# A change to a kernel

A Trainium2 kernel in Tile. Each change is traced through the code before it is run; then its result is given, and at the end why.

## The kernel

This version passes the check below. Parts that the changes do not touch are left out, as marked.

~~~python
import math
from contextlib import ExitStack
import numpy as np
import concourse.bass as bass
import concourse.bacc as bacc
import concourse.tile as tile
from concourse import mybir
from concourse.bass_utils import run_bass_kernel_spmd
from concourse.masks import make_identity
from concourse._compat import with_exitstack
F32 = mybir.dt.float32
I32 = mybir.dt.int32
U32 = mybir.dt.uint32
F32R = mybir.dt.float32r
BF16 = mybir.dt.bfloat16
AF = mybir.ActivationFunctionType
ALU = mybir.AluOpType
AX = mybir.AxisListType
PSUM = bass.MemoryType.PSUM
P = 128
T = 256
H = 16
D = 8
BT = 4
BLK = BT * P
E0, FF = 8, 512
E1 = 15
HID = 384
GRP = 4
EPS = 1e-5
NEG = -1e30
ROWS = ("b_v0", "b_c", "gamma", "beta", "b_v3", "b_proj", "b_router", "b_r2")
def head_of(m, j):
    return 8 * (m // 2) + 2 * j + m % 2
PERM = np.array([D * head_of(m, j) + d for m in range(4) for j in range(4) for d in range(D)])
def tables(nb):
# ... lines 37 to 46 left out
    which, sign = (p % D) % (D // 2), np.where(p % D < D // 2, f(1), f(-1))
    t["turn"] = (np.cos(ang2).astype(f)[:, which] + np.sin(ang2).astype(f)[:, which] * sign).T
    shift = np.stack([-((inner == 2 * m) | (inner == 2 * m + 1)).astype(f) for m in range(4)], 1)
    own = {"shift": np.repeat(shift[:, :, None], P, 2)}
# ... lines 51 to 59 left out
    own["fixed"] = np.broadcast_to(np.tile(fixed.reshape(1, 1, P), (1, 2, 1)), (P, 2, P))
# ... lines 61 to 63 left out
    t["place"] = p[:, None].astype(f)
    t["tiles"] = np.broadcast_to(np.arange(64, dtype=f), (P, 64))
    t["upper"] = (p[:, None] < p[None, :]).astype(f)
    t["pick8"] = np.broadcast_to(np.arange(E0, 0, -1, dtype=f), (P, E0))
    t["pick15"] = np.broadcast_to(np.arange(E1, 0, -1, dtype=f), (P, E1))
    at, n = {}, 0
    for k, v in t.items():
        at[k] = (n, n + v.shape[1])
        n += v.shape[1]
    return np.ascontiguousarray(np.concatenate(list(t.values()), 1), dtype=f), at, own
@with_exitstack
def four_layers(ctx: ExitStack, tc: tile.TileContext, a: dict, out: bass.AP, at: dict):
    nc = tc.nc
    V, S, G, PE = nc.vector, nc.scalar, nc.gpsimd, nc.tensor
    N = a["x"].shape[0]
    NT = N // P
    NBLK = N // BLK
    CAP = max(math.ceil(N * 2 * 1.25 / E0), 1)
    const = ctx.enter_context(tc.tile_pool(name="const", bufs=1))
    wts = ctx.enter_context(tc.tile_pool(name="wts", bufs=1))
    work = ctx.enter_context(tc.tile_pool(name="work", bufs=2))
    small = ctx.enter_context(tc.tile_pool(name="small", bufs=3))
    ps = ctx.enter_context(tc.tile_pool(name="ps", bufs=1, space=PSUM))
    dram = ctx.enter_context(tc.tile_pool(name="dram", bufs=2, space=bass.MemoryType.DRAM))
    def two_banks(name):
        return ps.tile([P, 2, BLK], F32, tag="s", bufs=3, name=name)
    def one_bank(name):
        return ps.tile([P, BLK], F32, tag="o", bufs=1, name=name)
    def av_bank(name):
        return ps.tile([P, BLK], F32, tag="av", bufs=1, name=name)
    xb = [const.tile([P, BT, P], F32, tag=f"x{i}", name=f"x{i}") for i in range(NBLK)]
    def load_x(i):
        nc.sync.dma_start(
            xb[i], a["x"][i * BLK : (i + 1) * BLK, :].rearrange("(t p) d -> p t d", p=P)
        )
    def load(name, shape=None, src=None, dtype=F32, tag=None):
        src = a[name] if src is None else src
        t = wts.tile(list(shape or src.shape), dtype, tag=tag or name, name=name)
        nc.sync.dma_start(t, src)
        return t
    for i in range(NBLK):
        load_x(i)
    tab = load("tables")
    def c(name):
        return tab[:, at[name][0] : at[name][1]]
    cols = load("cols")
    rows_w = a["rows"].shape[1]
    rows_t = load("rows", (P, rows_w), a["rows"].partition_broadcast(P))
    row = {}
    n = 0
# ... lines 114 to 128 left out
    ident = const.tile([P, P], F32, tag="ident", name="ident")
    make_identity(nc, ident)
    ones = const.tile([P, P], F32, tag="ones", name="ones")
    V.memset(ones, 1.0)
    vaug = []
    for i in range(2):
        t = const.tile([P, BT, H // 2, 48], F32, tag=f"vaug{i}", name=f"vaug{i}")
# ... lines 136 to 140 left out
    for i in range(2):
        t = const.tile([P, 2, P], F32, tag=f"maxs{i}", name=f"maxs{i}")
        nc.sync.dma_start(t, a["fixed"])
        maxs.append(t)
    def rounded(name):
        raw = work.tile(list(a[name].shape), F32, tag="e", bufs=4, name=f"{name}_raw")
        nc.sync.dma_start(raw, a[name])
        t = const.tile(list(a[name].shape), F32R, tag=name, name=name)
        G.tensor_copy(t, raw)
        return t
    shift, shift3, slopes = rounded("shift"), rounded("shift3"), rounded("slopes")
    half = {}
    for name in ("ident", "later", "laterT"):
        src = ident
        if name in a:
            src = work.tile([P, P], F32, tag="e", bufs=4, name=f"{name}_raw")
            nc.sync.dma_start(src, a[name])
        half[name] = const.tile([P, P], BF16, tag=f"{name}16", name=f"{name}16")
        G.tensor_copy(half[name], src)
    def inverse_root(var, n, name):
        def thin(tag, dtype=F32):
            return small.tile([P, n], dtype, tag=tag, bufs=2, name=f"{tag}_{name}")
# ... lines 163 to 166 left out
        for _ in range(3):
# ... lines 168 to 171 left out
        return y
    def normalize(srcs, dst_of, name):
        n = len(srcs) * BT
        mv = small.tile([P, n, 2], F32, tag="mv", name=f"mv_{name}")
        for i, src in enumerate(srcs):
            st = small.tile([P, BT, 6], F32, tag="bnst", name=f"bnst_{name}_{i}")
            for t in range(BT):
                V.bn_stats(st[:, t, :], src[:, t, :])
                V.bn_aggr(mv[:, i * BT + t, :], st[:, t, :])
        rs = inverse_root(mv[:, :, 1], n, name)
        for i, src in enumerate(srcs):
            dst = dst_of(i)
            for t in range(BT):
                k = i * BT + t
                V.tensor_scalar(
                    dst[:, t, :], src[:, t, :], mv[:, k, 0:1], rs[:, k : k + 1], ALU.subtract, ALU.mult
                )
    xn, xT = {}, {}
    def transposed(l, i):
        tr = one_bank(f"trx{l}_{i}_{nc.next_id()}")
        for t in range(BT):
            PE.transpose(tr[:, t * P : (t + 1) * P], xn[l, i][:, t, :], ident)
        tag, bufs = ("xT", 2) if l % 2 == 0 else ("xTo", 2)
        xT[l, i] = work.tile([P, BLK], F32, tag=tag, bufs=bufs, name=f"xT{l}_{i}_{nc.next_id()}")
        S.copy(xT[l, i], tr)
    def pre_norm(l, i):
        tag, bufs = ("xn", NBLK) if l < 3 else ("xno", 1)
        xn[l, i] = work.tile([P, BT, P], F32, tag=tag, bufs=bufs, name=f"xn{l}_{i}")
        normalize([xb[i]], lambda k: xn[l, i], f"{l}_{i}")
        transposed(l, i)
    def route(l, n, ne, k, logits, bias, pick, gates, chosen=None):
        nm = f"{l}_{n}_{nc.next_id()}"
        all_ = work.tile([P, 2, 2 * n * ne], F32, tag="e", bufs=4, name=f"all_{nm}") if l == 0 else None
        def wide(tag):
            if all_ is None:
                return small.tile([P, n, ne], F32, tag=tag, bufs=1, name=f"{tag}_{nm}")
            k = ("lg", "pr", "cur", "sel").index(tag)
            return all_.rearrange("p a (b n e) -> p (a b) n e", b=2, e=ne)[:, k]
        def thin(tag):
            return small.tile([P, n], F32, tag=tag, bufs=2, name=f"{tag}_{nm}")
        def over(x):
            return x.unsqueeze(2).to_broadcast([P, n, ne])
        def along(x):
            return x.unsqueeze(1).to_broadcast([P, n, ne])
        lg = wide("lg")
        if bias is None:
            V.tensor_copy(lg, logits)
        else:
            V.tensor_tensor(lg, logits, along(bias), ALU.add)
        mx = thin("mx")
        V.tensor_reduce(mx, lg, AX.X, ALU.max)
        V.tensor_tensor(lg, lg, over(mx), ALU.subtract)
        S.activation(lg, lg, AF.Exp)
        sm = thin("sm")
        V.tensor_reduce(sm, lg, AX.X, ALU.add)
# ... lines 227 to 231 left out
        for i in range(k):
            mx = thin("mx")
            V.tensor_reduce(mx, cur, AX.X, ALU.max)
            key = wide("lg")
            V.tensor_tensor(key, cur, over(mx), ALU.is_equal)
            V.tensor_tensor(key, key, along(pick), ALU.mult)
            mk = thin("mk")
            V.tensor_reduce(mk, key, AX.X, ALU.max)
            hot = wide("hot") if chosen is None else chosen[i]
            V.tensor_tensor(hot, key, over(mk), ALU.is_equal)
            if i < k - 1:
                nxt = wide("cur") if i == 0 else cur
# ... lines 244 to 251 left out
    def capacity(g):
        def wide(name):
            return work.tile([P, E0, NT], F32, tag="cap", bufs=3, name=name)
        def over(x):
            return x.unsqueeze(2).to_broadcast([P, E0, NT])
        def total(x, name):
            part = small.tile([P, E0], F32, tag="cap_part", name=f"part_{name}")
            V.tensor_reduce(part, x, AX.X, ALU.add)
            tot = one_bank(f"tot_{name}")
            PE.matmul(tot[:, :E0], ones, part, start=True, stop=True)
            return tot[:, :E0]
        thr = const.tile([P, E0], I32, tag="cap_thr", name="cap_thr")
        V.memset(thr, 0)
        cmp = wide("cap_cmp")
        for bit in range(29, -1, -1):
            cand = small.tile([P, E0], I32, tag="cap_cand", name=f"cand{bit}")
# ... lines 268 to 270 left out
            hit = small.tile([P, E0], I32, tag="cap_hit", name=f"hit{bit}")
# ... lines 272 to 275 left out
        above = wide("cap_above")
        V.tensor_tensor(above, g, tf, ALU.is_gt)
        V.tensor_tensor(cmp, g, tf, ALU.is_equal)
        room = const.tile([P, E0], F32, tag="cap_room", name="cap_room")
        V.tensor_scalar(room, total(above, "above"), -1.0, float(CAP), ALU.mult, ALU.add)
        run, _ = ranks(cmp, E0, NT, "cap")
# ... lines 282 to 285 left out
    def ranks(m, ne, n, name):
# ... lines 287 to 290 left out
        keep = work.tile([P, ne, n], F32, tag="pick", bufs=1, name=f"keep_{name}")
        V.memset(keep, 1.0)
        V.memset(keep[:, :, 0:1], 0.0)
        run = work.tile([P, ne, n], F32, tag="rank", bufs=1, name=f"rank_{name}")
        runf = run.rearrange("p e t -> p (e t)")
        V.tensor_tensor_scan(runf, keep.rearrange("p e t -> p (e t)"), sums[:, :w], 0.0, ALU.mult, ALU.add)
        counts = small.tile([P, ne], F32, tag="counts", bufs=2, name=f"counts_{name}")
# ... lines 298 to 303 left out
    def per_choice(hot, x, ne, n, name):
        t = work.tile([P, n, ne], F32, tag="pick", bufs=1, name=f"pick_{name}")
        V.tensor_tensor(t, hot, x.rearrange("p e t -> p t e"), ALU.mult)
        got = small.tile([P, n], F32, tag="picked", bufs=6, name=f"picked_{name}")
        V.tensor_reduce(got, t, AX.X, ALU.add)
        return got
    def indices(n, tag, name, bufs):
        return small.tile([P, n], U32, tag=tag, bufs=bufs, name=name)
    def scatter(rows, idx, l, blks, name):
        for n, i in enumerate(blks):
            for t in range(BT):
                k = n * BT + t
                yield 1.5
                x = G.indirect_dma_start(
                    out=rows[:, :], out_offset=bass.IndirectOffsetOnAxis(ap=idx[:, k : k + 1], axis=0),
                    in_=xn[l, i][:, t, :], in_offset=None, bounds_check=rows.shape[0] - 1, oob_is_err=False,
                )
                tc.add_to_no_dep_group(name, x.ins)
                tc.declare_no_dep(x.ins, group=name, reason="no row is written twice")
    def slots(name, rows, result, at_tile, w, nf, w1s, w2s, bias):
        one = len(w1s) == 1
        xs = work.tile([P, BT, P], F32, tag="xs", bufs=2, name=f"xs_{name}")
        view = lambda d: d[at_tile * P : (at_tile + w) * P, :].rearrange("(t p) d -> p t d", p=P)
        nc.sync.dma_start(xs[:, :w, :], view(rows))
        tr = one_bank(f"trs_{name}")
        for t in range(w):
            PE.transpose(tr[:, t * P : (t + 1) * P], xs[:, t, :], ident)
        xg = work.tile([P, BLK], F32, tag="xg", bufs=2, name=f"xg_{name}")
        S.copy(xg[:, : w * P], tr[:, : w * P])
        yield 0.2 * w
        if one:
            hs = []
            for f in range(0, nf, 2):
# ... lines 337 to 342 left out
                h = work.tile([P, 2, BLK], F32, tag="hT", bufs=3, name=f"h_{name}_{f}")
                S.activation(h[:, :, : w * P], ph[:, :, : w * P], AF.Relu)
                hs.append(h)
                yield 0.45 * w
            part = lambda t, f: hs[f // 2][:, f % 2, t * P : (t + 1) * P]
        else:
            ph = two_banks(f"ph_{name}")
            h = work.tile([P, 2, BLK], F32, tag="hT", bufs=3, name=f"h_{name}")
            at_ = lambda x, c: x[:, c // BT, c % BT * P : (c % BT + 1) * P]
            for t in range(w):
                for f in range(nf):
                    PE.matmul(
                        at_(ph, t * nf + f), w1s[t][:, f * P : (f + 1) * P], xg[:, t * P : (t + 1) * P],
                        start=True, stop=True,
                    )
            for t in range(w):
                for f in range(nf):
                    S.activation(at_(h, t * nf + f), at_(ph, t * nf + f), AF.Relu, bias=bias[t][:, f : f + 1])
            yield 0.25 * w * nf
            part = lambda t, f: at_(h, t * nf + f)
        po = one_bank(f"po_{name}")
        for t in range(w):
# ... lines 365 to 369 left out
        ys = work.tile([P, BT, P], F32, tag="ys", bufs=2, name=f"ys_{name}")
        S.copy(ys[:, :w, :].rearrange("p t d -> p (t d)"), po[:, : w * P])
        nc.sync.dma_start(view(result), ys[:, :w, :])
        yield 0.22 * w * nf
    def combine(i, result, choices, name):
        for t in range(BT):
            for k, (idx, gate) in enumerate(choices(t)):
                y = work.tile([P, P], F32, tag="yg", bufs=4, name=f"yg_{name}_{t}{k}")
                G.indirect_dma_start(
                    out=y, out_offset=None, in_=result[:, :],
                    in_offset=bass.IndirectOffsetOnAxis(ap=idx, axis=0),
                )
                V.scalar_tensor_tensor(xb[i][:, t, :], y, gate, xb[i][:, t, :], ALU.mult, ALU.add)
            yield 1.5
    def spread(l, i, src, name, inner):
        mem = dram.tile([P, 2, 2, BLK], F32, tag=name, name=f"{name}m_{l}_{i}")
        for rep in range(2):
            nc.sync.dma_start(mem[:, rep, :, :] if inner else mem[:, :, rep, :], src.bitcast(F32))
        return mem.rearrange("(m d) a b t -> (d a b) m t", m=4)
    def fetch(l, b, h):
        got = []
        for name, rows in zip("qk", qk[l, b // 2]):
            dst = work.tile([P, 2, T], F32R, tag=f"{name}x", bufs=5, name=f"{name}x_{l}_{b}{h}")
            at_ = b % 2 * T
            nc.sync.dma_start(dst.bitcast(F32), rows[:, 2 * h : 2 * h + 2, at_ : at_ + T])
            got.append(dst)
        fetched[l, b, h] = got
        yield 0
    def halves(l, i, s):
        return work.tile([P, 2, BLK], F32R, tag="half", bufs=1, name=f"half{s}_{l}_{i}")
    def queries_keys(l, i):
        got = []
        for s in range(2):
            x = halves(l, i, s)
            if l == 0:
                parts = []
                pqs = two_banks(f"pq{s}_{l}_{i}")
                for k, ang in enumerate(("cos", "sin")):
                    pq = pqs[:, k, :]
                    PE.matmul(
                        pq, wa0[:, (2 * s + k) * P : (2 * s + k + 1) * P], xT[l, i], start=True, stop=True
                    )
                    u = work.tile([P, BLK], F32, tag="blk", bufs=4, name=f"rope{s}{k}_{i}")
                    V.scalar_tensor_tensor(
                        u.rearrange("p (b t) -> p b t", t=T),
                        pq.rearrange("p (b t) -> p b t", t=T),
                        cols[:, 2 * s + k : 2 * s + k + 1],
                        c(ang).unsqueeze(1).to_broadcast([P, BLK // T, T]),
                        ALU.add,
# ... lines 419 to 422 left out
                f = work.tile([P, BLK], F32, tag="blk", bufs=4, name=f"rope2{s}_{i}")
                G.tensor_tensor(f, parts[0], parts[1], ALU.add)
                S.copy(x[:, 0, :], f)
                G.tensor_tensor(x[:, 1, :], f, x[:, 0, :].bitcast(F32), ALU.subtract)
            else:
                w = wa2 if l == 2 else wa3
                pq = one_bank(f"pq{s}_{l}_{i}")
                PE.matmul(pq, w[:, s * P : (s + 1) * P], xT[l, i], start=True, stop=True)
                for b in range(BLK // T):
                    k = slice(b * T, (b + 1) * T)
                    if l == 2:
                        turn = c("turn")[:, i * (BLK // T) + b : i * (BLK // T) + b + 1]
                        S.activation(x[:, 0, k], pq[:, k], AF.Copy, scale=turn)
                        V.scalar_tensor_tensor(
                            x[:, 1, k], pq[:, k], turn, x[:, 0, k].bitcast(F32), ALU.mult, ALU.subtract
                        )
                if l == 3:
# ... lines 440 to 443 left out
                    )
            got.append(spread(l, i, x, "qk"[s], s == 1))
            yield 2
        qk[l, i] = got
    def values(l, i):
        w = {0: wa0[:, 4 * P : 5 * P], 2: wa2[:, 2 * P : 3 * P], 3: wa3[:, 2 * P : 3 * P]}[l]
        pv = one_bank(f"pv{l}_{i}")
        for t in range(BT):
            PE.matmul(pv[:, t * P : (t + 1) * P], xT[l, i][:, t * P : (t + 1) * P], w, start=True, stop=True)
        va = vaug[i % 2]
        for k in range(2):
            src = pv.rearrange("p (t h k d) -> p t h k d", t=BT, k=2, d=D)[:, :, :, k, :]
            dst = va[:, :, :, 32 * k : 32 * k + D]
            if l == 2:
                V.tensor_copy(dst, src)
            else:
                b = row[f"b_v{l}"].rearrange("p (h k d) -> p h k d", k=2, d=D)[:, :, k, :]
                V.tensor_tensor(dst, src, b.unsqueeze(1).to_broadcast([P, BT, H // 2, D]), ALU.add)
        vals[l, i] = va
        yield 2
    scale = 1.0 / math.sqrt(D)
    def hide_later(s, which):
        PE.matmul(
            s.rearrange("p (g k) -> p g k", g=2)[:, :, 0:P],
            half["ident"], half[which].unsqueeze(1).to_broadcast([P, 2, P]), start=False, stop=True,
        )
    qk, vals, fetched, tops, products = {}, {}, {}, {}, {}
    def strip(j):
        return slice(32 * j, 32 * j + 32)
    def front(l, b, h):
# ... lines 474 to 476 left out
        if h == 0:
            tops[l, b] = small.tile([P, 4, 4, 2], F32, tag="mraw", bufs=2, name=f"mraw_{nm}")
        mraw = tops[l, b]
        for g in range(2):
            m = 2 * h + g
            s1 = [two_banks(f"s1_{nm}_{m}{u}") for u in range(2)]
            for q in range(2):
                for j in range(4):
                    lo = q * P if causal else q * T
                    w = P if causal and q == 0 else T
                    PE.matmul(
                        s1[j // 2][:, j % 2, lo : lo + w], qx[strip(j), g, q * P : (q + 1) * P],
                        kx[strip(j), g, :w], start=not causal or q == 0, stop=not causal,
                    )
            if causal:
# ... lines 492 to 499 left out
            for u in range(2):
                to = mraw[:, m, 2 * u : 2 * u + 2, :]
                if causal:
                    for q, (lo, hi) in enumerate(((0, P), (P, P + T))):
                        V.tensor_reduce(to[:, :, q], s1[u][:, :, lo:hi], AX.X, ALU.max)
                else:
                    V.tensor_reduce(to, s1[u].rearrange("p j (q k) -> p j q k", q=2), AX.X, ALU.max)
            yield 2.5
        if h == 0:
# ... lines 509 to 512 left out
        for q in range(2):
            V.tensor_copy(parts[:, q, :, 0:8:2].bitcast(F32R), raw[:, q])
            V.tensor_tensor(parts[:, q, :, 1:8:2], raw[:, q], parts[:, q, :, 0:8:2], ALU.subtract)
        tr = one_bank(f"trm_{nm}")
        for q in range(2):
            PE.transpose(tr[:, q * P : (q + 1) * P], mx[:, q, :], ident)
        top = tops[l, b] = work.tile([P, T], F32R, tag="top", name=f"top_{nm}")
        S.copy(top, tr[:, :T])
        yield 1
    def back(l, b, h):
# ... lines 523 to 532 left out
        def times_values(m):
            half, slot = divmod(m, 2)
            for k in range(2):
                w0 = P if causal and k else 0
                for j in range(4):
                    PE.matmul(
                        av[32 * j : 32 * j + 32, half * T + w0 : (half + 1) * T],
                        va[:, 2 * bb + k, 4 * half + j, 16 * slot : 16 * slot + 32],
                        es[m][j // 2][:, j % 2, k * T : k * T + T - w0],
                        start=k == 0 and slot == 0, stop=k == 1 and slot == 1,
                    )
        for g in range(2):
            m = 2 * h + g
            s2 = [two_banks(f"s2_{nm}_{m}{u}") for u in range(2)]
            for k in range(2):
                lo, hi = k * T, w if k else T
                for j in range(4):
                    PE.matmul(
                        s2[j // 2][:, j % 2, lo:hi], kx[strip(j), g, k * P : (k + 1) * P],
                        qx[strip(j), g, T - (hi - lo) : T], start=k == 0, stop=False,
                    )
            if causal:
                for k in range(2):
                    lo, hi = k * T, w if k else T
                    for j in range(4):
                        PE.matmul(
                            s2[j // 2][:, j % 2, lo:hi], shift3[strip(j), m, k * P : (k + 1) * P],
                            top[strip(j), T - (hi - lo) :], start=False, stop=False,
                        )
                for j in range(4):
                    hide_later(s2[j // 2][:, j % 2, :], "laterT")
            else:
                for j in range(4):
                    PE.matmul(
                        s2[j // 2][:, j % 2, :].rearrange("p (k q) -> p k q", k=2), shift[strip(j), m, :],
                        top[strip(j), :].unsqueeze(1).to_broadcast([32, 2, T]), start=False, stop=True,
                    )
            es[m] = []
            for u in range(2):
                e = work.tile([P, 2, 2 * T], F32, tag="e", bufs=4, name=f"e_{nm}_{m}{u}")
                S.activation(e[:, :, :w], s2[u][:, :, :w], AF.Exp, scale=scale)
                es[m].append(e)
            yield 2
            if g:
                times_values(m - 1)
                yield 0.5
        times_values(2 * h + 1)
        yield 0.5
        if h == 0:
            return
        avs = work.tile([P, 2 * T], F32, tag="avs", bufs=1, name=f"avs_{nm}")
        S.copy(avs, av)
        tr = av_bank(f"tra_{nm}")
        for half in range(2):
            for q in range(2):
                PE.transpose(
                    tr[:, (2 * q + half) * P : (2 * q + half + 1) * P],
                    avs[:, half * T + q * P : half * T + (q + 1) * P], ident,
                )
        t4 = tr.rearrange("p (g s r) -> p g s r", s=2, r=16)
        rc = small.tile([P, 16, 2, 1], F32, tag="rc", name=f"rc_{nm}")
        V.reciprocal(rc, t4[:, :, :, D : D + 1])
        y = work.tile([P, 2, P], F32, tag="y", name=f"y_{nm}")
        V.tensor_tensor(
            y.rearrange("p q (g s d) -> p (q g) s d", s=2, d=D), t4[:, :, :, 0:D],
            rc.to_broadcast([P, 16, 2, D]), ALU.mult,
        )
        xs = xb[i][:, 2 * bb : 2 * bb + 2, :]
        if not causal:
            V.tensor_tensor(xs, xs, y, ALU.add)
        else:
            tr = av_bank(f"try_{nm}")
            for q in range(2):
                PE.transpose(tr[:, q * P : (q + 1) * P], y[:, q, :], ident)
            yT = work.tile([P, T], F32, tag="yT", bufs=1, name=f"yT_{nm}")
            S.copy(yT, tr[:, :T])
            po = av_bank(f"poy_{nm}")
            for q in range(2):
# ... lines 611 to 613 left out
    def hide_later(s, which):
        PE.matmul(
            s.rearrange("p (g k) -> p g k", g=2)[:, :, 0:P],
            half["ident"], half[which].unsqueeze(1).to_broadcast([P, 2, P]), start=False, stop=True,
        )
    def logits_of(l, i, w, ne, po, at_tile):
        for t in range(BT):
            k = at_tile + t
            PE.matmul(po[:, k * ne : (k + 1) * ne], xT[l, i][:, t * P : (t + 1) * P], w, start=True, stop=True)
    def gates_T(l, i, g, ne):
        tr = one_bank(f"trg{l}_{i}")
        for t in range(BT):
            PE.transpose(tr[:ne, t * P : (t + 1) * P], g[:, t, :], ident)
        gT = work.tile([ne, BLK], F32, tag="gT", bufs=1, name=f"gT{l}_{i}")
        V.tensor_copy(gT, tr[:ne, :])
        return gT
    def add_rows(i, po):
        xf = xb[i].rearrange("p t d -> p (t d)")
        V.tensor_tensor(xf, xf, po, ALU.add)
    g0 = const.tile([P, E0, NT], F32, tag="g0", name="g0")
    chosen0 = [const.tile([P, NT, E0], BF16, tag=f"chosen{k}", name=f"chosen{k}") for k in range(2)]
    nothing = work.tile([P, P], F32, tag="ys", bufs=2, name="nothing")
    V.memset(nothing, 0.0)
    def empty(rows):
        n = rows.shape[0] // P
        nc.sync.dma_start(
            rows.rearrange("(t p) d -> p t d", p=P), nothing.unsqueeze(1).to_broadcast([P, n, P])
        )
    rows0 = dram.tile([E0 * CAP, P], F32, tag="rows0", bufs=1, name="rows0")
    result0 = dram.tile([E0 * CAP, P], F32, tag="result0", bufs=1, name="result0")
    empty(rows0)
    SORTED = {1: (E1, 3, 1), 2: (E0, 1, FF // P)}
    tiles, rows, results = {}, {}, {}
    for l, (ne, nk, _) in SORTED.items():
        tiles[l] = (GRP * BLK * nk - ne) // P + ne
        for g in range(NBLK // GRP):
            shape = [tiles[l] * P, P]
            rows[l, g] = dram.tile(shape, F32, tag=f"rows{l}{g}", bufs=1, name=f"rows{l}{g}")
            results[l, g] = dram.tile(shape, F32, tag=f"result{l}{g}", bufs=1, name=f"result{l}{g}")
            empty(rows[l, g])
    def route_0():
        lgs = work.tile([P, NT, E0], F32, tag="pick", bufs=1, name="lg0")
        for i in range(NBLK):
            pre_norm(0, i)
            lg = one_bank(f"lg0_{i}")
            logits_of(0, i, wr0, E0, lg, 0)
            V.tensor_copy(
                lgs[:, i * BT : (i + 1) * BT, :], lg[:, : BT * E0].rearrange("p (t e) -> p t e", e=E0)
            )
        route(
            0, NT, E0, 2, lgs, None, c("pick8"),
            g0.rearrange("p e t -> p t e"), chosen0,
        )
    taken0 = []
    def sort_0():
        yield from capacity(g0)
        m = work.tile([P, E0, NT], F32, tag="cap", bufs=3, name="kept0")
        V.tensor_scalar(m, g0, 0.0, None, ALU.is_gt)
        slot, _ = ranks(m, E0, NT, "l0")
# ... lines 673 to 675 left out
        for k in range(2):
            at_ = per_choice(chosen0[k], slot, E0, NT, f"slot{k}")
            kept = per_choice(chosen0[k], m, E0, NT, f"kept{k}")
            gate = small.tile([P, NT], F32, tag=f"gate{k}", bufs=1, name=f"gate{k}")
            V.tensor_copy(gate, per_choice(chosen0[k], g0, E0, NT, f"gate{k}"))
            V.tensor_tensor(at_, at_, kept, ALU.mult)
            back = indices(NT, f"back{k}", f"back{k}", 1)
            V.tensor_copy(back, at_)
            V.tensor_scalar(kept, kept, -float(E0 * CAP), float(E0 * CAP), ALU.mult, ALU.add)
            idx = indices(NT, f"to{k}", f"to{k}", 1)
            V.tensor_tensor(idx, at_, kept, ALU.add)
            to.append(idx)
            taken0.append((back, gate))
        yield 1
        for i in range(NBLK):
            for k in range(2):
                yield from scatter(rows0, to[k][:, i * BT : (i + 1) * BT], 0, [i], "to0")
    def expert_weights(name):
        return work.tile([P, 2 * FF + FF // P], F32, tag="we", bufs=3, name=name)
    def ffn_0():
        per = CAP // P
        for e in range(E0):
            w = expert_weights(f"we0_{e}")
            nc.sync.dma_start(w[:, : 2 * FF], a["experts_0"][e * P : (e + 1) * P, :])
            for t in range(0, per, BT):
                yield from slots(
                    f"0_{e}_{t}", rows0, result0, e * per + t, min(BT, per - t),
                    FF // P, [w[:, 0:FF]], [w[:, FF : 2 * FF]], None,
                )
    def combine_0(i):
        yield from combine(
            i, result0,
            lambda t: [(b[:, i * BT + t : i * BT + t + 1], g[:, i * BT + t : i * BT + t + 1]) for b, g in taken0],
            f"0_{i}",
        )
    lam = const.tile([P, 3], F32, tag="lam", name="lam")
    S.activation(lam[:, 0:1], cols[:, 6:7], AF.Exp, scale=-1.0)
    V.tensor_scalar(lam[:, 0:1], lam[:, 0:1], 1.0, None, ALU.add)
    V.reciprocal(lam[:, 0:1], lam[:, 0:1])
    V.tensor_scalar(lam[:, 1:2], lam[:, 0:1], -1.0, 1.0, ALU.mult, ALU.add)
    V.tensor_tensor(lam[:, 2:3], lam[:, 1:2], cols[:, 7:8], ALU.mult)
    gates, chosen, backs, ks, whose = {}, {}, {}, {}, {}
    def new_group(l, g):
        ne, nk, _ = SORTED[l]
        n = GRP * BT
        gates[l, g] = small.tile([P, n, ne], F32, tag=f"gates{l}", bufs=2, name=f"gates{l}_{g}")
        chosen[l, g] = [
            small.tile([P, n, ne], BF16, tag=f"hot{l}{k}", bufs=2, name=f"hot{l}{k}_{g}") for k in range(nk)
        ]
    def recurrence(i):
        pre_norm(1, i)
        lg = one_bank(f"lg1_{i}")
        logits_of(1, i, wr1, E1, lg, 0)
        at_ = i % GRP * BT
        if at_ == 0:
            new_group(1, i // GRP)
        own = gates[1, i // GRP][:, at_ : at_ + BT, :]
        route(
            1, BT, E1, 3, lg[:, : BT * E1].rearrange("p (t e) -> p t e", e=E1), row["b_router"],
            c("pick15"), own, [hot[:, at_ : at_ + BT, :] for hot in chosen[1, i // GRP]],
        )
        yield 3
        pb = one_bank(f"pb_{i}")
        PE.matmul(pb, wbc[:, 0:P], xT[1, i], start=True, stop=True)
        v = work.tile([P, BLK], F32, tag="blk", bufs=4, name=f"v1_{i}")
        S.activation(v, pb, AF.Identity, bias=lam[:, 2:3], scale=lam[:, 1:2])
        h = work.tile([P, BLK], F32, tag="blk", bufs=4, name=f"h1_{i}")
        for b in range(BLK // T):
# ... lines 744 to 752 left out
        z = work.tile([P, BT, P], F32, tag="blk", bufs=4, name=f"z_{i}")
        V.tensor_tensor(z, xn[1, i], po.rearrange("p (t d) -> p t d", t=BT), ALU.add)
        G.tensor_tensor(z, z, row["b_c"].unsqueeze(1).to_broadcast([P, BT, P]), ALU.add)
        yield 2
        normalize([z], lambda k: z, f"z_{i}")
        G.tensor_tensor(z, z, row["gamma"].unsqueeze(1).to_broadcast([P, BT, P]), ALU.mult)
        G.tensor_tensor(z, z, row["beta"].unsqueeze(1).to_broadcast([P, BT, P]), ALU.add)
        G.tensor_tensor(xb[i], xb[i], z, ALU.add)
        yield 1
    def shared_1(i):
        cw = small.tile([P, BT, E1 + 1], F32, tag="cw", bufs=2, name=f"cw_{i}")
# ... lines 764 to 768 left out
        h = work.tile([P, BLK], F32, tag="blk", bufs=4, name=f"h1s_{i}")
        S.activation(h, ph, AF.Relu, bias=cols[:, 8:9])
# ... lines 771 to 778 left out
    def prepare_2(k):
# ... lines 780 to 784 left out
        at_ = k % GRP * BT
# ... lines 786 to 788 left out
        route(
            2, BT, E0, 1, lg[:, : BT * E0].rearrange("p (t e) -> p t e", e=E0), row["b_r2"],
            c("pick8"), g, [hot[:, at_ : at_ + BT, :] for hot in chosen[2, k // GRP]],
        )
        yield 2
# ... lines 794 to 800 left out
    def sort(l, g):
        ne, nk, _ = SORTED[l]
# ... lines 803 to 805 left out
        m = work.tile([P, ne, n], F32, tag="cap", bufs=3, name=f"m_{nm}")
        flip = lambda x: x.rearrange("p t e -> p e t")
        V.tensor_copy(m, flip(hots[0]))
        for hot in hots[1:]:
            V.tensor_tensor(m, m, flip(hot), ALU.add)
        slot, counts = ranks(m, ne, n, nm)
        def per_expert(tag, dtype=F32):
            return small.tile([P, ne], dtype, tag=tag, bufs=2, name=f"{tag}_{nm}")
# ... lines 814 to 821 left out
        yield 2
        backs[l, g], ks[l, g] = [], []
        for k, hot in enumerate(hots):
            back = indices(n, f"back{l}{k}", f"back{k}_{nm}", 2)
            V.tensor_copy(back, per_choice(hot, slot, ne, n, f"s{k}_{nm}"))
            gate = small.tile([P, n], F32, tag=f"gate{l}{k}", bufs=2, name=f"gate{k}_{nm}")
            V.tensor_copy(gate, per_choice(hot, flip(gates[l, g]), ne, n, f"g{k}_{nm}"))
            backs[l, g].append(back)
            ks[l, g].append((back, gate))
        nt = tiles[l]
        past = work.tile([P, nt, ne], BF16, tag="pick", bufs=1, name=f"past_{nm}")
        V.tensor_tensor(
            past, c("tiles")[:, :nt].unsqueeze(2).to_broadcast([P, nt, ne]),
            ends.unsqueeze(1).to_broadcast([P, nt, ne]), ALU.is_ge,
        )
        of = small.tile([P, nt], F32, tag=f"of{l}", bufs=1, name=f"of_{nm}")
        V.tensor_reduce(of, past, AX.X, ALU.add)
        V.tensor_scalar(of, of, float(ne - 1), float(P), ALU.min, ALU.mult)
        whose[l, g] = indices(nt, f"whose{l}", f"whose_{nm}", 2)
        V.tensor_scalar(whose[l, g], of, c("place"), None, ALU.add)
        yield 2
        for j in range(GRP):
            for back in backs[l, g]:
                yield from scatter(
                    rows[l, g], back[:, j * BT : (j + 1) * BT], l, [g * GRP + j], f"to{l}{g}"
                )
    def sorted_experts(l, g):
        _, _, nf = SORTED[l]
# ... lines 850 to 853 left out
        for j in range(0, tiles[l], at_once):
            n = min(at_once, tiles[l] - j)
            ws = []
            for k in range(n):
# ... lines 858 to 867 left out
            yield from slots(
                f"{l}_{g}_{j}", rows[l, g], results[l, g], j, n, nf, [w[:, 0:each] for w in ws],
                [w[:, each : 2 * each] for w in ws], [w[:, 2 * each :] for w in ws],
            )
    def combine_sorted(l, i):
        g, at_ = i // GRP, i % GRP * BT
        yield from combine(
            i, results[l, g],
            lambda t: [(b[:, at_ + t : at_ + t + 1], w[:, at_ + t : at_ + t + 1]) for b, w in ks[l, g]],
            f"{l}_{i}",
        )
    w3 = {}
    def weights_3():
        w3[0] = wts.tile([P, 3, HID], F32, tag="w3", name="w3")
        for k in range(3):
            raw = work.tile([P, HID], I32, tag="blk", bufs=4, name=f"w3i{k}")
            nc.sync.dma_start(raw, a["ffn_3"][:, k * HID : (k + 1) * HID])
            V.tensor_scalar(w3[0][:, k, :], raw, float(np.float32(1.0 / 127.0)), None, ALU.mult)
    nh = HID // P
    def prepare_3(k):
        pre_norm(3, k)
        yield 2
        yield from queries_keys(3, k)
    def ffn_3(i):
        hs = wts.tile([P, nh, BLK], F32, tag="h3", name=f"h3_{i}")
        for f in range(nh):
            s = slice(f * P, (f + 1) * P)
            pp = two_banks(f"pp_{i}_{f}")
            pg, pu = pp[:, 0, :], pp[:, 1, :]
            PE.matmul(pg, w3[0][:, 0, s], xT[3, i], start=True, stop=True)
            PE.matmul(pu, w3[0][:, 1, s], xT[3, i], start=True, stop=True)
            t = work.tile([P, BLK], F32, tag="blk", bufs=4, name=f"t3_{i}_{f}")
            S.activation(t, pg, AF.Tanh, scale=0.5)
            V.scalar_tensor_tensor(t, t, 1.0, pg, ALU.add, ALU.mult)
            V.tensor_tensor(hs[:, f, :], pu, t, ALU.mult)
# ... lines 903 to 910 left out
        yield 2
    done = set()
    def prepare_0(k):
        transposed(0, k)
        yield 1
        yield from queries_keys(0, k)
    def values_of(l, k):
        yield from values(l, k)
        if l == 3:
            G.tensor_tensor(
                xb[k], xb[k], row["b_proj"].unsqueeze(1).to_broadcast([P, BT, P]), ALU.add
            )
    def finish(k):
        nc.sync.dma_start(
            out[k * BLK : (k + 1) * BLK, :].rearrange("(t p) d -> p t d", p=P), xb[k]
        )
        yield 0
    def weights():
        weights_3()
        yield 0
    blocks = range(NBLK)
    of = lambda g: range(g * GRP, (g + 1) * GRP)
    lanes_of = {}
    def task(lane, name, steps, *needs):
        lanes_of.setdefault(lane, []).append((name, steps, [n for n in needs if n]))
    heads = [(l, b) for l in (0, 2, 3) for b in range(N // T)]
    attended = lambda l, k: [("back", l, 2 * k, 1), ("back", l, 2 * k + 1, 1)]
    whole = lambda l, k: attended(l, k) + [("combine", l, k)]
    for n, (l, b) in enumerate(heads):
        k = b // 2
        for h in range(2):
            old = 2 * n + h - 5
            freed = ("back", *heads[old // 2], old % 2) if old >= 0 else None
            task("fetch", ("fetch", l, b, h), fetch(l, b, h), ("qk", l, k), freed)
            task(
                "front", ("front", l, b, h), front(l, b, h), ("fetch", l, b, h),
                ("back", *heads[n - 2], 1) if n >= 2 else None,
            )
            task("back", ("back", l, b, h), back(l, b, h), ("front", l, b, 1), ("values", l, k))
        if b % 2 == 0:
            task(
                "values", ("values", l, k), values_of(l, k), ("qk", l, k),
                ("back", *heads[n - 3], 1) if n >= 4 else None,
            )
            then = [("fetch", *heads[n - 3], 1), ("values", heads[n - 4][0], heads[n - 4][1] // 2)] if n >= 4 else []
            if l == 0:
                task("prep", ("qk", 0, k), prepare_0(k), *then)
            elif l == 2:
                task("prep2", ("qk", 2, k), prepare_2(k), ("combine", 1, k), ("shared", 1, k), ("sort", 1, k // GRP), *then)
            else:
                task(
                    "prep3", ("qk", 3, k), prepare_3(k), *whole(2, k), ("weights", 3, 0), *then,
                    ("feed", 3, k - 2) if k > 1 else ("shared", 1, NBLK - 1),
                )
    for k in blocks:
        task("prep", ("recur", 1, k), recurrence(k), *whole(0, k), ("shared", 1, k - 2) if k > 1 else None)
        task("shared", ("shared", 1, k), shared_1(k), ("recur", 1, k))
        task("feed3", ("feed", 3, k), ffn_3(k), ("qk", 3, k))
        task("feed3", ("finish", 3, k), finish(k), *attended(3, k))
    task("feed", ("sort", 0, 0), sort_0(), ("route", 0, 0))
    task("feed", ("feed", 0, 0), ffn_0())
    for k in blocks:
        task("feed", ("combine", 0, k), combine_0(k))
    for l in (1, 2):
        for g in range(NBLK // GRP):
            name = ("recur", 1) if l == 1 else ("qk", 2)
            task("sort", ("sort", l, g), sort(l, g), *[(*name, k) for k in of(g)])
            task("feed", ("feed", l, g), sorted_experts(l, g), ("sort", l, g))
            for k in of(g):
                task("feed", ("combine", l, k), combine_sorted(l, k))
    task("prep3", ("weights", 3, 0), weights(), ("shared", 1, 0))
    lanes_of["prep3"].insert(0, lanes_of["prep3"].pop())
    route_0()
    done.add(("route", 0, 0))
    lanes = [[0.0, lane] for lane in lanes_of.values()]
    while any(lane for _, lane in lanes):
        ready = [x for x in lanes if x[1] and all(d in done for d in x[1][0][2])]
        assert ready, [x[1][0] for x in lanes if x[1]]
        now = min(x[0] for x in ready)
        for x in lanes:
            if x not in ready:
                x[0] = max(x[0], now)
        x = min(ready, key=lambda x: x[0])
        name, steps, _ = x[1][0]
        try:
            x[0] += next(steps)
        except StopIteration:
            done.add(name)
            x[1].pop(0)
def expert_rows(w1, w2, b1=None):
    e, d, f = w1.shape
    got = [w1, w2.reshape(e, f // P, P, d).transpose(0, 2, 1, 3).reshape(e, P, f)]
    if b1 is not None:
        got.append(b1.reshape(e, f // P, P).transpose(0, 2, 1))
    return np.concatenate(got, 2).reshape(e * P, -1)
def layout(i):
    cat, asc = np.concatenate, np.ascontiguousarray
    nb = i["L0_attn_x"].shape[0]
    swap = np.arange(P) ^ 1
    w, b = i["L0_attn_W_qkv"], i["L0_attn_b_qkv"]
    q, k, v = w[:P][PERM], w[P : 2 * P][PERM], w[2 * P :]
    bq, bk, bv = b[:P][PERM], b[P : 2 * P][PERM], b[2 * P :]
    w3, b3 = i["L3_attn_W_attn"], i["L3_attn_b_attn"]
    a = {
        "x": i["L0_attn_x"].reshape(nb * T, P),
        "tables": tables(nb)[0],
        **tables(nb)[2],
        "cols": np.stack(
            [bq, bq[swap], bk, bk[swap], b3[:P][PERM], b3[P : 2 * P][PERM], i["L1_attn_log_lambda_raw"],
             i["L1_attn_bb"], i["L1_ffn_sb1"]], 1,
        ),
        "rows": cat(
            [bv, i["L1_attn_bc"], i["L1_attn_gamma"], i["L1_attn_beta"], b3[2 * P :], i["L3_attn_b_proj"],
             i["L1_ffn_router_b"], i["L2_ffn_br"]]
# ... lines 1025 to 1045 left out
def kernel(**inputs):
# ... lines 1047 to 1050 left out
    for name, x in layout(inputs).items():
        arrays[f"in_{name}"] = x
        args[name] = nc.dram_tensor(f"in_{name}", x.shape, mybir.dt.from_np(x.dtype), kind="ExternalInput").ap()
    out = nc.dram_tensor("out_0", (shape[0] * T, P), F32, kind="ExternalOutput").ap()
# ... lines 1055 to 1059 left out
~~~

## The check

Each version is built for the chip and then run in the instruction-level simulator with its race detector on. The run must end, and the outputs must be finite and agree with the reference within bounds. A version can fail by a data race, a semaphore race, a deadlock, NaN or inf, wrong values, a read of memory that it has not written, or a refusal by the build. The simulator fills memory that was never written with NaN and refuses most reads of bytes that still belong to an earlier tile. Tile gives a tile its slot at its first write; tiles of one tag take their slots in the order in which the code first writes them, while other ready work may be reordered; a deadlock over slots is found when the kernel is built.

## Change 1, to the kernel above

~~~diff
--- before.py
+++ after.py
@@ -85,6 +85,14 @@
     small = ctx.enter_context(tc.tile_pool(name="small", bufs=3))
     ps = ctx.enter_context(tc.tile_pool(name="ps", bufs=1, space=PSUM))
     dram = ctx.enter_context(tc.tile_pool(name="dram", bufs=2, space=bass.MemoryType.DRAM))
+    last = {}
+    def in_turn(tag, x):
+        if tag in last:
+            tc.add_manual_dep(
+                x.ins, last[tag].ins.name,
+                mybir.DependencyInfo(mybir.DependencyClass.NoSync, mybir.DependencyReason.DATA), reason="in turn",
+            )
+        last[tag] = x
     def two_banks(name):
         return ps.tile([P, 2, BLK], F32, tag="s", bufs=3, name=name)
     def one_bank(name):
@@ -193,7 +201,7 @@
             PE.transpose(tr[:, t * P : (t + 1) * P], xn[l, i][:, t, :], ident)
         tag, bufs = ("xT", 2) if l % 2 == 0 else ("xTo", 2)
         xT[l, i] = work.tile([P, BLK], F32, tag=tag, bufs=bufs, name=f"xT{l}_{i}_{nc.next_id()}")
-        S.copy(xT[l, i], tr)
+        in_turn(tag, S.copy(xT[l, i], tr))
     def pre_norm(l, i):
         tag, bufs = ("xn", NBLK) if l < 3 else ("xno", 1)
         xn[l, i] = work.tile([P, BT, P], F32, tag=tag, bufs=bufs, name=f"xn{l}_{i}")
@@ -391,7 +399,7 @@
         for name, rows in zip("qk", qk[l, b // 2]):
             dst = work.tile([P, 2, T], F32R, tag=f"{name}x", bufs=5, name=f"{name}x_{l}_{b}{h}")
             at_ = b % 2 * T
-            nc.sync.dma_start(dst.bitcast(F32), rows[:, 2 * h : 2 * h + 2, at_ : at_ + T])
+            in_turn("fetch", nc.sync.dma_start(dst.bitcast(F32), rows[:, 2 * h : 2 * h + 2, at_ : at_ + T]))
             got.append(dst)
         fetched[l, b, h] = got
         yield 0
@@ -570,7 +578,7 @@
             es[m] = []
             for u in range(2):
                 e = work.tile([P, 2, 2 * T], F32, tag="e", bufs=4, name=f"e_{nm}_{m}{u}")
-                S.activation(e[:, :, :w], s2[u][:, :, :w], AF.Exp, scale=scale)
+                in_turn("e", S.activation(e[:, :, :w], s2[u][:, :, :w], AF.Exp, scale=scale))
                 es[m].append(e)
             yield 2
             if g:
@@ -982,21 +990,31 @@
     lanes_of["prep3"].insert(0, lanes_of["prep3"].pop())
     route_0()
     done.add(("route", 0, 0))
-    lanes = [[0.0, lane] for lane in lanes_of.values()]
-    while any(lane for _, lane in lanes):
-        ready = [x for x in lanes if x[1] and all(d in done for d in x[1][0][2])]
-        assert ready, [x[1][0] for x in lanes if x[1]]
-        now = min(x[0] for x in ready)
-        for x in lanes:
-            if x not in ready:
-                x[0] = max(x[0], now)
-        x = min(ready, key=lambda x: x[0])
-        name, steps, _ = x[1][0]
-        try:
-            x[0] += next(steps)
-        except StopIteration:
-            done.add(name)
-            x[1].pop(0)
+    tasks = {name: steps for lane in lanes_of.values() for name, steps, _ in lane}
+    order = []
+    G0, G1 = of(0), of(1)
+    def attend(l, ks):
+        got = []
+        for k in ks:
+            got += [("qk", l, k), ("values", l, k)]
+            for b in (2 * k, 2 * k + 1):
+                for h in range(2):
+                    got += [("fetch", l, b, h), ("front", l, b, h)]
+                for h in range(2):
+                    got += [("back", l, b, h)]
+        return got
+    order += [("sort", 0, 0)] + attend(0, G0) + [("feed", 0, 0)] + [("combine", 0, k) for k in blocks]
+    rec = lambda ks, g: [x for k in ks for x in (("recur", 1, k), ("shared", 1, k))] + [("sort", 1, g), ("feed", 1, g)] + [("combine", 1, k) for k in ks]
+    f2 = lambda ks, g: [("sort", 2, g), ("feed", 2, g)] + [("combine", 2, k) for k in ks]
+    order += rec(G0, 0) + attend(0, G1) + attend(2, G0) + f2(G0, 0) + rec(G1, 1) + attend(2, G1) + f2(G1, 1)
+    order += [("weights", 3, 0)]
+    for g in (G0, G1):
+        order += attend(3, g) + [("feed", 3, k) for k in g] + [("finish", 3, k) for k in g]
+    assert len(set(order)) == len(order)
+    for n in order:
+        for _ in tasks.pop(n):
+            pass
+    assert not tasks, list(tasks)
 def expert_rows(w1, w2, b1=None):
     e, d, f = w1.shape
     got = [w1, w2.reshape(e, f // P, P, d).transpose(0, 2, 1, 3).reshape(e, P, f)]
~~~

### Trace

1. The diff, hunk by hunk.
   - A dictionary `last` and a helper `in_turn(tag, x)`, which records a NoSync edge between `x` and the previous instruction under the same key. No buffer.
   - `transposed`: the `S.copy` into the `xT` or `xTo` tile (work pool, 2 buffers each) gets that edge.
   - `fetch`: the DMA into a `qx` or `kx` tile (5 buffers each) gets it.
   - `back`: the Exp into an `e` tile (4 buffers) gets it.
   - The lane loop, which honoured each task's `needs`, is replaced by a fixed list `order`. Each generator is run to its end in that order. This touches tags whose tiles live across tasks, among them `xn`, `xT`, `xTo`, `qx`, `kx`, `s`, `mraw`, `top`, the DRAM tiles `q` and `k`, and `vaug`.

2. The edges. `tc.add_manual_dep(x.ins, last[tag].ins.name, ...)` names the new instruction first and the older one second. Does this point backwards in time, so that no cycle arises? `last[tag] = x` is set after the call, so the second argument is always an instruction traced earlier. The `xT` and `xTo` copies are all on ScalarE, as are the Exps; the fetches are all DMAs on `nc.sync`. Each key therefore stays on one issuing engine, where a NoSync edge only fixes issue order. Data order still comes from the tracked accesses. The edges alone make no race, but they do fix the order of the `xTo` copies for good: 3,0 then 3,1 then 3,2 then 3,3.

3. Names in `order`. `G0, G1 = of(0), of(1)` gives blocks 0-3 and 4-7, so this list fits NBLK = 8. The input shape is in the left-out reference, so that number is not printed; `tasks.pop(n)` and `assert not tasks` would catch a different one. Does every task appear once? `attend(l, ks)` yields qk, values, two heads times fetch, front and back for two halves. Layers 0, 2 and 3 are attended over both groups. The recur, shared, sort, feed and combine tasks of layers 1 and 2 come from `rec` and `f2`. `weights`, `feed 3` and `finish 3` come at the end. Layer 0 has sort, feed and combine over `blocks`. The list is complete.

4. Layer 0 order. `sort_0` scatters `xn[0, i]` for all eight blocks, and `attend(0, G0)` re-transposes blocks 0-3. `rec(G0, 0)` then makes `xn[1,0]` to `xn[1,3]` before `attend(0, G1)` has read `xn[0,4]` to `xn[0,7]`. Are the `xn` slots enough? The tag has NBLK = 8 buffers. `xn[0,0..3]` have had their last readers (scatter and `prepare_0`), so four slots are free; four old and four new tiles fill eight. `sort(1, 0)` scatters the layer-1 tiles before `attend(2, G0)` asks for four more slots. The count holds.

5. Residuals. `recurrence(k)` needs `whole(0, k)`. For k = 0..3 `attend(0, G0)` and all `combine 0` precede it; for k = 4..7 `attend(0, G1)` precedes `rec(G1, 1)`. `prepare_2(k)` needs combine 1, shared 1 and sort 1 of its group: for group 0 these are in `rec(G0, 0)`, and for group 1 `rec(G1, 1)` stands before `attend(2, G1)`. Layer 3 starts after both `f2` lists. The values added to `xb` see the order that the old `needs` asked for.

6. Attention inside one pair. For b = 0 the order is fetch 0, front 0, fetch 1, front 1, back 0, back 1. `back` needed `("front", l, b, 1)`, and that is met. Live `qx` tiles: 2 of 5. `top` and `mraw`: one pair at a time. `vaug[i % 2]` is rewritten by values(k+2) after the backs of k in code order. DRAM `q` and `k` tiles: one block's in use, 2 buffers. All of these move forward.

7. `xT` for layers 0 and 2 (tag `xT`, 2 buffers): printed readers are `queries_keys`, `values` and the router logits, all in the qk and values tasks of the same block (parts of `prepare_2` are left out). `xTo` for layer 1: readers are `recurrence(i)` and the partly hidden `shared_1(i)`, adjacent in `rec`. At most one block is pending, so there is no pressure.

8. `xTo` in layer 3. Which readers has `xT[3, k]`? `queries_keys(3, k)`, `values(3, k)` and, in `ffn_3`, `PE.matmul(pg, w3[0][:, 0, s], xT[3, i], ...)` and the `pu` matmul. The old loop carried `("feed", 3, k - 2) if k > 1` on the `prep3` task, so at most two of these tiles waited for their feed. The new tail is `attend(3, g) + [("feed", 3, k) for k in g]`. Trips for g = G0:
   - k = 0: `xT[3,0]` takes one slot. Its last reader is in `ffn_3(0)`.
   - k = 1: `xT[3,1]` takes the second. Its last reader is in `ffn_3(1)`.
   - k = 2: `S.copy(xT[3,2], tr)` needs a slot. Neither tile is released before its `ffn_3` matmuls, which the code traces after k = 3.

9. Can the scheduler pull `ffn_3(0)` forward to free the slot? Its data, `xT[3,0]` and `w3`, is ready by then. Its first step, though, is `pp = two_banks(...)`, a tile of tag `s` (3 buffers), first written by the `pg` matmul. Tiles of one tag are first written in code order. Before `pp_0_0` in code order stand all the `s1_` and `s2_` tiles of heads b = 4..7, from `front` and `back` of blocks 2 and 3. The first of them is `PE.matmul(s1[j // 2]..., qx[...], kx[...])`, where `qx` is fetched from the rows that `queries_keys(3, 2)` spread from `PE.matmul(pq, w[...], xT[3, 2], ...)`.

10. The cycle closes: the copy into `xT[3,2]` waits for the slot of `xT[3,0]` or `xT[3,1]`. That slot waits for an `ffn_3` matmul, whose `pp` tile waits behind `s1` of block 2. That `s1` waits for `qx`, which waits for `xT[3,2]`. More `s` buffers being idle does not matter, because the first-write order holds. The `one_bank` tile `tr` of that copy is also stuck in the single `o` buffer. No schedule avoids this.

11. Remaining tags after the finding. `xno` (1 buffer) has only `transposed` as a printed reader, so it frees at once. `e` has 4 buffers and `times_values(m - 1)` follows the four Exps of g = 0 and 1, so `es` fits. `h3` is reused in order with its block. Nothing here fails sooner, and the new operands are only handles, legal on every engine.

12. Weighing. Layer order and residual order hold, and the edges are sound. Layer 3 holds four `xTo` tiles alive over two slots, with readers behind later `s` tiles. Slot cycles are found while the kernel is built, so this is met before any simulation of values. The forecast is a deadlock.

Verdict before the run: it deadlocks (chance of passing: 3 in 100).

### Result

The version deadlocked.

~~~text
DeadlockException: Deadlock detected!
Tile xT3_2_15711_15712 (needed by I-15713, InstTensorCopy from kernel.py::204) is waiting for a slot of tag 'xTo' of pool 'work' (bufs=2); all of that tag's slots are held by xT3_0_14461_14462, xT3_1_15086_15087.
Tile xn3_4_17069 (needed by I-17099, InstTensorScalarPtr from kernel.py::194) is waiting for a slot of tag 'xno' of pool 'work' (bufs=1); all of that tag's slots are held by xn3_3_16296.
Tile mv_3_7_18945 (needed by I-18948, InstBNStatsAggregate from kernel.py::188) is waiting for a slot of tag 'mv' of pool 'small' (bufs=3); all of that tag's slots are held by mv_3_4_17070, mv_3_5_17695, mv_3_6_18320.
Tile ny_3_6_18332 (needed by I-18336, InstTensorScalarPtr from kernel.py::174) is waiting for a slot of tag 'ny' of pool 'small' (bufs=2); all of that tag's slots are held by ny_3_4_17082, ny_3_5_17707.
If the tiles on a line above must be live at the same time, raise bufs= for their tag or give some of them another tag.
  line 1073, in kernel: with tile.TileContext(nc) as tc:
~~~

## Trying a fix

Steps 8 to 10 found it: `xT3_2` waits for an `xTo` slot (bufs=2) held by `xT3_0` and `xT3_1`. The lines for `xno`, `mv` and `ny` are pile-up behind it. A repair must trace each layer-3 feed before two later blocks need slots, in both groups.

~~~diff
--- before.py
+++ after.py
@@ -1009,6 +1009,6 @@
     order += rec(G0, 0) + attend(0, G1) + attend(2, G0) + f2(G0, 0) + rec(G1, 1) + attend(2, G1) + f2(G1, 1)
     order += [("weights", 3, 0)]
-    for g in (G0, G1):
-        order += attend(3, g) + [("feed", 3, k) for k in g] + [("finish", 3, k) for k in g]
+    for k in blocks:
+        order += attend(3, [k]) + [("feed", 3, k), ("finish", 3, k)]
     assert len(set(order)) == len(order)
     for n in order:
~~~

Each `xT3_k` now meets its last reader in `ffn_3(k)` before block k + 1 is traced, so one of two `xTo` slots is pending in code order. The list still names every task once, and `finish` follows both backs. No space is added. `h3` (one buffer) stays with its block. What remains is a slip in left-out lines, or rounding from the changed order of residual sums reaching a router; both look unlikely. Chance of passing: 88 in 100.

The patched version passed the check.

The run confirms that tracing each layer-3 feed with its block clears the `xTo` wait and that the rest of the fixed list builds and agrees with the reference; the patched version was not run on a chip. It cures the fault and gives up the grouping of four feeds. "A repair must trace each layer-3 feed" is false: by slot count, `bufs` of 4 for `xTo` would also do, untried and needing space.

## Why change 1 failed

The rule that decides the case is given with the check: a tile takes its slot at its first write, and tiles of one tag are first written in code order. A reader whose own output is the first write of a new tile therefore cannot run ahead of earlier tiles of that output's tag that are still unwritten, even to free a slot of another tag.

The passing kernel protected the two `xTo` slots with `("feed", 3, k - 2) if k > 1` among the `prep3` needs; the fixed list dropped it.

On a chip. The build stops while the instructions are being ordered, so no program exists and nothing reaches a chip.

The trace in hindsight. The forecast was right, and steps 8 to 10 decided it.

Step 7 is false where it puts the `xT` readers "all in the qk and values tasks of the same block": the layer 0 logits are read in `route_0`, through `logits_of(0, i, wr0, E0, lg, 0)`.

Step 11 is false in that `xno` "frees at once": the message shows `xn3_3` still holding it, likely because its transposes need the single `o` bank behind the stuck `trx3_2` tile.

Step 1 is false where it lists `s` among the tags whose tiles live across tasks: every printed `two_banks` tile is written and read inside one task.

The `s` link in step 9 is not named in the message; it follows from the printed code and the first-write rule. The patched version settles that the in-turn edges and the rest of the list pass. Steps 7 and 8 rested partly on left-out lines of `prepare_2`, `shared_1` and `ffn_3`.

To carry over. When a scheduler driven by `needs` is replaced by a fixed task list, take each dropped need that guards a slot and count how many tiles of that tag are written before the last reader of the oldest, against its `bufs`. Then check whether that reader can still run early, or writes a tile that must come after unwritten tiles of its own tag.
